# Transformer layer with rotary multi-query attention and top-two expert feed-forward

A Trainium2 kernel in raw Bass, and a series of changes to it. Each change is traced through the code, then its result is given.

The kernel runs eight batches of 512 tokens through layer norm, causal attention with 16 query heads over one key head, and a feed-forward stage with two experts per token. In the attention loop PE writes score banks into S[n % 3], DVE takes row maxima from them, and the maxima return by DMA as rows 96 to 99 of QQ, so that one matmul yields shifted scores for Exp. DVE splits queries and keys into high and low parts, ACT evacuates PSUM, Pool does the cosine products and the reciprocal square roots, and SP issues most DMAs. KK and QQ are doubled by batch parity, and counting semaphores with thresholds that grow with the batch order the hand-overs of the loop. A router then fills expert lists, and blocks of 128 listed rows pass through the experts and are added to xres.

## The inputs

The reference program's inputs, by name, type and shape:

~~~text
L0_attn_x: float32 [8, 512, 256]
L0_attn_Wq: float32 [256, 256]
L0_attn_bq: float32 [256]
L0_attn_Wk: float32 [256, 16]
L0_attn_bk: float32 [16]
L0_attn_Wv: float32 [256, 16]
L0_attn_bv: float32 [16]
L0_attn_Wo: float32 [256, 256]
L0_attn_bo: float32 [256]
L0_ffn_W1: float32 [8, 256, 1024]
L0_ffn_b1: float32 [8, 1024]
L0_ffn_W2: float32 [8, 1024, 256]
L0_ffn_b2: float32 [8, 256]
L0_ffn_Wr: float32 [256, 8]
L0_ffn_br: float32 [8]
~~~

## The kernel

This version passes the check below. Parts that the changes do not touch are left out, as marked.

~~~python
from contextlib import ExitStack
import numpy as np
import concourse.bass as bass
from concourse import mybir
F32 = mybir.dt.float32
F32R = mybir.dt.float32r
BF16 = mybir.dt.bfloat16
I32 = mybir.dt.int32
ALU = mybir.AluOpType
ACT = mybir.ActivationFunctionType
AX = mybir.AxisListType
P = 128
B, T, D = 8, 512, 256
H, HD = 16, 16
QT = T // P
KD = D // P
NT = B * QT
N = B * T
E, F = 8, 1024
KF = F // P
EPS = 1e-5
QSCALE = HD ** -0.5
PAIRS = H // 2
GROUPS = H // 4
BIG = -1e38
S_BANKS = 4 + 8 + 16 + 16
HALF_BANKS = S_BANKS // 2
T_BANKS = 10
MAX_BLOCKS = (2 * N + E * (P - 1)) // P
LIST_ROWS = E * (N // P) + 1
PAD = 2 * N
WE = KD * F + KF * D
NBIAS = E * KF + KD + 1
EARLY = 1
PREP = 15
ROUTE = 32
R_SCORES, R_MASKS, R_DIFF, R_RANK = 1, 20, 21, 25
TABLE, ROWS_AT, IDS_AT = 24, 12, 17
C_ID, C_MA, C_MB, C_REV, C_BASE, C_CNT, C_BLK, C_COL, C_IDS = (
    0, 128, 129, 130, 138, 146, 178, 178 + MAX_BLOCKS, 179 + MAX_BLOCKS)
C_END = C_IDS + 2 * QT
CB_ID, CB_S, CB_T, CB_U, CB_ONE, CB_END = 0, 128, 256, 384, 512, 640
def constants():
    row = np.arange(P)
    c = np.zeros((P, C_END), np.float32)
    c[:, C_ID:C_ID + P] = np.eye(P)
    c[:96, C_MA] = (row[:96] % 32) < 16
    c[:96, C_MB] = (row[:96] % 32) >= 16
    c[96:100, C_MA] = [1, 0, 1, 0]
    c[96:100, C_MB] = [0, 1, 0, 1]
    c[:, C_REV:C_REV + E] = E - np.arange(E)
    c[:, C_BASE:C_BASE + E] = N * np.arange(E)
    c[:, C_CNT:C_CNT + N // P] = P * np.arange(N // P)
    c[:, C_BLK:C_BLK + MAX_BLOCKS] = np.arange(MAX_BLOCKS)
    c[:, C_COL] = row
    c[:, C_IDS:C_END] = row[:, None] + (N * np.arange(2)[:, None] + P * np.arange(QT) - T).reshape(1, -1)
    b = np.zeros((P, CB_END), np.float32)
    b[:, CB_ID:CB_ID + P] = np.eye(P)
    b[:, CB_S:CB_S + P] = np.where(row[None, :] > row[:, None], BIG, 0)
    b[:, CB_T:CB_T + P] = np.where(row[:, None] > row[None, :], BIG, 0)
    b[:, CB_U:CB_U + P] = row[:, None] < row[None, :]
    b[:, CB_ONE:CB_ONE + P] = 1
    half = HD // 2
    theta = np.float32(10000.0) ** (-np.arange(half, dtype=np.float32) / np.float32(half))
    freqs = np.arange(T, dtype=np.float32)[:, None] * theta[None, :].astype(np.float32)
    cos, sin = np.cos(freqs).astype(np.float32).T, np.sin(freqs).astype(np.float32).T
    rope = np.zeros((P, 2, T), np.float32)
    for r in range(P):
        d = r % HD
        if d < half:
            rope[r, 0] = cos[d]
            rope[r, 1] = -sin[d] if d < half // 2 else sin[d]
        else:
            rope[r, 0] = 1
    return c, b, rope
def rotation():
    q = HD // 4
    return [i + q if i % HD < q else i - q if i % HD < 2 * q else i for i in range(32)]
def layer(nc, x, Wq, bq, Wk, bk, Wv, bv, Wo, bo, W1, b1, W2, b2, Wr, br, const, constb, rope, out):
    xn2_dram = nc.dram_tensor("xn2_rows", (N, D), F32, kind="Internal").ap()
    list_dram = nc.dram_tensor("expert_lists", (LIST_ROWS * P, 1), I32, kind="Internal").ap()
    y_dram = nc.dram_tensor("expert_rows", (2 * N, D), F32, kind="Internal").ap()
    with ExitStack() as ctx:
        def sem(name):
            return ctx.enter_context(nc.semaphore(name))
        def sb(name, shape, dt=F32, stack=ctx):
            return stack.enter_context(nc.sbuf_tensor(name, shape, dt))
        S = [ctx.enter_context(nc.psum_tensor(f"S{i}", [P, 512], F32)) for i in range(3)]
        TT = [ctx.enter_context(nc.psum_tensor(f"T{i}", [P, 512], F32)) for i in range(2)]
        PV = ctx.enter_context(nc.psum_tensor("PV", [P, 512], F32))
        M = [ctx.enter_context(nc.psum_tensor(f"M{i}", [P, 512], F32)) for i in range(2)]
        Y = [PV, S[2]]
# ... lines 93 to 104 left out
        W = sb("W", [P, E, WE], F32, ffn)
# ... lines 106 to 126 left out
        st = [sb(f"st{i}", [P, QT, 6]) for i in range(2)]
        mv = [sb(f"mv{i}", [P, QT, 2]) for i in range(2)]
        veps = [sb(f"veps{i}", [P, QT]) for i in range(2)]
        rstd = [sb(f"rstd{i}", [P, QT]) for i in range(2)]
        xh = [sb(f"xh{i}", [P, QT, D]) for i in range(2)]
        xT = [sb(f"xT{i}", [P, KD, T]) for i in range(2)]
        qraw = sb("qraw", [P, 3, T])
        qrot = sb("qrot", [P, 3, T])
        qhi = sb("qhi", [P, 2, T], F32R)
        qlo = sb("qlo", [P, 2, T], F32R)
        khl = sb("khl", [P, T], F32R)
        KK = [[sb(f"K{p}{s}", [P, T], F32R) for s in range(2)] for p in range(2)]
        QQ = [sb(f"Q{p}", [P, PAIRS, T], F32R) for p in range(2)]
        Va = [sb(f"V{p}", [P, QT, 32]) for p in range(2)]
        nmax = sb("nmax", [P, QT, H])
        nsplit = sb("nsplit", [P, QT, 2 * H], F32R)
        mT = sb("mT", [2 * H, T], F32R)
        prob = sb("prob", [P, T_BANKS, 512])
        oT = sb("oT", [P, GROUPS, T])
        rden = sb("rden", [P, QT, H])
        on = sb("on", [P, QT, D])
        oT2 = sb("oT2", [P, KD, T])
        sc = sb("sc", [P, QT, E])
        tmp = sb("tmp", [P, QT, E])
        oh = sb("oh", [P, 2, QT, E])
# ... lines 152 to 190 left out
        xh_s = [sem("xh_ln1"), sem("xh_ln2")]
        xt_full = [sem("xt_full_ln1"), sem("xt_full_ln2")]
        xt_sb = [sem("xt_sb_ln1"), sem("xt_sb_ln2")]
        bo_added = sem("bo_added")
        qkv_full = sem("qkv_full")
        qkv_sb = sem("qkv_sb")
        shuffled = sem("shuffled")
        cos_mul = sem("cos_mul")
        sin_mul = sem("sin_mul")
        roped = sem("roped")
        hi_s = sem("hi_s")
        klo_s = sem("klo_s")
        ka_s = sem("ka_s")
        split_s = sem("split_s")
        stack_in = [sem("stack_in0"), sem("stack_in1")]
        s_full = sem("s_full")
        s_max = sem("s_max")
        nsplit_s = sem("nsplit_s")
        mt_full = sem("mt_full")
        mt_sb = sem("mt_sb")
        m_in = sem("m_in")
        t_full = sem("t_full")
        exps = sem("exps")
        v_full = sem("v_full")
        v_sb = sem("v_sb")
        pv_full = sem("pv_full")
# ... lines 217 to 253 left out
        NSETUP = 20
        S_SLOTS = 27
# ... lines 256 to 265 left out
        def half_banks(t):
            for qt, nh in ((0, 4), (1, 2), (2, 1), (3, 1)):
                for h in range(8 * t, 8 * t + 8, nh):
                    yield qt, h, nh
        PARTS = ((0, 1), (2, 0), (1, 1))
        BANKS = [*half_banks(0), *half_banks(1)]
        def banks_of(g, k):
            if g == 0:
                return range(0)
            at = T_BANKS * (g - 1) + k
            return range(min(S_BANKS, S_BANKS * at // S_SLOTS), min(S_BANKS, S_BANKS * (at + 1) // S_SLOTS))
        def blocks(eng, body):
            body(0, 0, True)
            body(1, 1, True)
            with eng.Fori(1, (MAX_BLOCKS - 1) // 2) as j:
                body(2 * j, 0, True)
                body(2 * j + 1, 1, True)
            body(MAX_BLOCKS - 1, 0, False)
        def settle(eng, at):
            if not isinstance(at, int):
                eng.sem_inc(settled, 1)
# ... lines 287 to 289 left out
        def _(sp):
            def load(dst, src):
                sp.dma_start(dst, src).then_inc(setup_in, 16)
            for b in range(B):
                if b == 2:
# ... lines 295 to 310 left out
                if b >= 2:
                    sp.wait_ge(x_in[b % 2], 16 * (b // 2))
                sp.dma_start(xres[:, QT * b:QT * b + QT, :],
                             x[b].rearrange("(i p) d -> p i d", p=P)).then_inc(x_in[b % 2], 16)
            sp.wait_ge(prep, 1)
            sp.dma_start(list_dram.rearrange("(p n) a -> p (n a)", p=P), padrows[:, :]).then_inc(list_init, 16)
            def weights(e):
                sp.dma_start(W[:, e, 0:KD * F].rearrange("p (k n) -> p k n", k=KD),
                             W1[e].rearrange("(k p) n -> p k n", p=P)).then_inc(weights_in[e], 16)
                sp.dma_start(W[:, e, KD * F:WE].rearrange("p (k n) -> p k n", k=KF),
                             W2[e].rearrange("(k p) n -> p k n", p=P)).then_inc(weights_in[e], 16)
            def stack(b, par, t):
                sp.wait_ge(split_s, 3 * b + (1 if t == 0 else 3))
                for g in range(4):
                    pair = 4 * t + g
                    for part, src in ((0, qhi), (1, qhi), (2, qlo)):
                        sp.dma_start(QQ[par][32 * part:32 * part + 32, pair, :].bitcast(F32),
                                     src[32 * g:32 * g + 32, t, :].bitcast(F32)).then_inc(stack_in[t], 16)
            def prologue():
                stack(0, 0, 0)
                stack(0, 0, 1)
                maxima_in(0, 0)
                for e in range(EARLY):
                    weights(e)
                sp.dma_start(b2b[:, :, :], b2.partition_broadcast(P)).then_inc(weights_in[0], 16)
            def maxima_in(b, par):
                sp.wait_ge(mt_sb, b + 1)
                for part in range(2):
                    for one in range(2):
                        at = H * part + one
                        sp.dma_start(QQ[par][96 + 2 * part + one:97 + 2 * part + one, :, :].bitcast(F32),
                                     mT[at:at + H - 1:2, :].bitcast(F32)).then_inc(m_in, 16)
            def step(s, par, a, d, _):
                if a:
# ... lines 345 to 350 left out
            def store(b):
                sp.wait_ge(xh_s[1], QT * b + QT)
                sp.dma_start(xn2_dram[bass.ds(T * b, T), :].rearrange("(i p) d -> p i d", p=P),
                             xh[1][:, :, :]).then_inc(xn2_out, 16)
            steps(sp, prologue, step, lambda: store(B - 1))
            sp.wait_ge(table, TABLE)
            sp.wait_ge(xn2_out, 16 * B)
            for e in range(EARLY, E):
                weights(e)
            for e in range(E):
                sp.wait_ge(weights_in[e], 48 if e == 0 else 32)
                sp.sem_inc(weights_ready, 1)
            for i in range(2):
                sp.wait_ge(scat[i], 16 * ((MAX_BLOCKS + 1 - i) // 2))
            sp.wait_ge(f2_full, MAX_BLOCKS)
            yv = y_dram.rearrange("(c i p) d -> p c i d", p=P, c=2)
            for b in range(B):
# ... lines 368 to 371 left out
            for b in range(B):
                sp.wait_ge(sum_s, QT * b + QT)
                sp.dma_start(out[b].rearrange("(i p) d -> p i d", p=P),
                             xres[:, QT * b:QT * b + QT, :]).then_inc(out_done, 16)
            sp.wait_ge(out_done, 16 * B)
        @block.gpsimd
        def _(pool):
            def rsqrt(n, b):
                pool.wait_ge(eps_in[n], b + 1)
                pool.tensor_tensor(rstd[n][:, :], veps[n][:, :], minus_half[:, :], ALU.pow).then_inc(rstd_s[n], 1)
            def rope_one(b, i, t, rows):
                pool.wait_ge(shuffled, 3 * b + i + 1)
                raw = qraw[0:rows, t, :]
                pool.tensor_tensor(raw, raw, ropes[0:rows, 0, :], ALU.mult).then_inc(cos_mul, 1)
            def rope_all(b):
                rope_one(b, 0, 0, P)
                rope_one(b, 1, 2, 96)
                rope_one(b, 2, 1, P)
            def add_bo(b):
                pool.wait_ge(xh_s[0], QT * b + QT)
                xb = xres[:, bass.ds(QT * b, QT), :]
                pool.tensor_tensor(xb, xb, bob[:, :].unsqueeze(1).broadcast_to([P, QT, D]),
                                   ALU.add).then_inc(bo_added, 1)
            def scatter_ids(b):
                pool.wait_ge(route, ROUTE * b + ROUTE)
                settle(pool, b)
                for c in range(2):
                    for i in range(QT):
                        pool.indirect_dma_start(
                            out=list_dram[:, :], out_offset=bass.IndirectOffsetOnAxis(ap=pos[:, c, i:i + 1], axis=0),
                            in_=idi[:, c, i:i + 1], in_offset=None).then_inc(listed, 16)
            def prologue():
                pool.wait_ge(prep, 2)
                rsqrt(0, 0)
                pool.wait_ge(setup_in, 16 * NSETUP)
                rsqrt(0, 1)
                rope_all(0)
                add_bo(0)
                pool.wait_ge(list_init, 16)
            def step(s, par, a, d, ln):
                if a:
                    rope_all(s + 1)
                    add_bo(s + 1)
                if d:
                    rsqrt(1, s - 1)
# ... lines 417 to 420 left out
            def last():
                rsqrt(1, B - 1)
                scatter_ids(B - 1)
# ... lines 424 to 426 left out
            pool.indirect_dma_start(
                out=ids_r[:, :], out_offset=None, in_=list_dram.rearrange("(r n) a -> r (n a)", n=P),
                in_offset=bass.IndirectOffsetOnAxis(ap=rowi[0:MAX_BLOCKS, 0:1], axis=0)).then_inc(rows_in, 16)
            pool.wait_ge(table, TABLE)
            pool.wait_ge(xn2_out, 16 * B)
# ... lines 432 to 465 left out
        def _(act):
            def evac_xT(n, b, k):
                act.wait_ge(xt_full[n], KD * b + k + 1)
                if n == 0 and not (isinstance(b, int) and b == 0):
                    act.wait_ge(qkv_full, 3 * b)
                if n == 1 and not (isinstance(b, int) and b == 0):
                    act.wait_ge(sc_full, b)
                act.activation(xT[n][:, k, :], M[1 - k if n == 0 else k][:, :], ACT.Copy).then_inc(xt_sb[n], 1)
# ... lines 474 to 490 left out
            def exp_bank(s, g, k):
                stage = 0 if k < 4 else 1 if k < 8 else 2
                act.wait_ge(t_full, GROUPS * T_BANKS * s + T_BANKS * g + k + 1)
                if not (isinstance(s, int) and s == 0 and g == 0):
                    act.wait_ge(pv_full, 3 * GROUPS * s + 3 * g + stage - 2)
                act.activation(prob[:, k, :], TT[k % 2][:, :], ACT.Exp).then_inc(exps, 1)
            def evac_oT(s, g):
                act.wait_ge(pv_full, 3 * GROUPS * s + 3 * g + 3)
                if not (isinstance(s, int) and s == 0):
                    act.wait_ge(otr_full, QT * s)
                act.activation(oT[:, g, :], PV[:, :], ACT.Copy).then_inc(ot_sb, 1)
            def evac_oTT(b, k):
                act.wait_ge(ott_full, KD * b + k + 1)
                if not (isinstance(b, int) and b == 0):
                    act.wait_ge(wo_full, 2 * b)
                act.activation(oT2[:, k, :], M[k][:, :], ACT.Copy).then_inc(ott_sb, 1)
            def gate_exp(b):
                act.wait_ge(route, ROUTE * b + R_DIFF)
                act.activation(gex[:, :], gex[:, :], ACT.Exp).then_inc(gexp, 1)
            def prologue():
                act.wait_ge(prep, PREP)
                for k in range(KD):
                    evac_xT(0, 0, k)
                for i in range(3):
                    evac_qkv(0, i)
                evac_v(0, 0)
                evac_mT(0)
            def evac_mT(b):
                act.wait_ge(mt_full, b + 1)
                if not (isinstance(b, int) and b == 0):
                    act.wait_ge(m_in, 64 * b)
                act.activation(mT[:, :], M[0][0:2 * H, :], ACT.Copy).then_inc(mt_sb, 1)
# ... lines 523 to 546 left out
            def last():
                for k in range(KD):
                    evac_oTT(B - 1, k)
                for k in range(KD):
                    evac_xT(1, B - 1, k)
                gate_exp(B - 1)
            steps(act, prologue, step, last)
            def evac_xgT(t, par):
                act.wait_ge(xgt_full, t + 1)
                if not (isinstance(t, int) and t < 2):
                    act.wait_ge(f1_full, 2 * t - 2)
                act.activation(xgT[par][:, :, :], M[0][:, 0:D].rearrange("p (k n) -> p k n", k=KD),
                               ACT.Copy).then_inc(xgt_sb, 1)
            def evac_h1(t):
                act.wait_ge(f1_full, 2 * t + 2)
                if not (isinstance(t, int) and t == 0):
                    act.wait_ge(htr_full, 2 * t)
                act.activation(hs[:, 512:1024], S[1][:, :], ACT.Copy).then_inc(hs1, 1)
# ... lines 565 to 578 left out
        def _(dve):
            def tile_of(b, i):
                return xres[:, bass.ds(QT * b + i, 1), :].rearrange("p a d -> p (a d)")
            def ln_stats(n, b, par):
                for i in range(QT):
                    if n == 0 and i == 0:
                        dve.wait_ge(x_in[par], 8 * (b - par) + 16)
                        settle(dve, b)
                    if n == 1 and i % 2 == 0:
                        dve.wait_ge(x2_s, 2 * b + i // 2 + 1)
                        settle(dve, b)
                    dve.bn_stats(st[n][:, i, :], tile_of(b, i)).then_inc(stats[n], 1)
                for i in range(QT):
                    dve.wait_ge(stats[n], QT * b + i + 1)
                    settle(dve, b)
                    dve.bn_aggr(mv[n][:, i, :], st[n][:, i, :]).then_inc(aggr[n], 1)
                dve.wait_ge(aggr[n], QT * b + QT)
                dve.tensor_scalar(veps[n][:, :], mv[n][:, :, 1], EPS, None, ALU.add).then_inc(eps_in[n], 1)
            def ln_apply(n, b):
                dve.wait_ge(rstd_s[n], b + 1)
                if not (isinstance(b, int) and b == 0):
                    dve.wait_ge(xt_full[n], KD * b)
                    if n == 1:
                        dve.wait_ge(xn2_out, 16 * b)
                for i in range(QT):
                    dve.tensor_scalar(xh[n][:, i, :], tile_of(b, i),
                                      mv[n][:, i, 0:1], rstd[n][:, i:i + 1], ALU.subtract, ALU.mult)\
                       .then_inc(xh_s[n], 1)
            def shuffle_one(b, i, t):
                dve.wait_ge(qkv_sb, 3 * b + i + 1)
                settle(dve, b)
                dve.stream_shuffle(qrot[:, t, :], qraw[:, t, :], ROT).then_inc(shuffled, 1)
            def sin_one(b, i, t, rows):
                dve.wait_ge(shuffled, 3 * b + i + 1)
                rot = qrot[0:rows, t, :]
                dve.tensor_tensor(rot, rot, ropes[0:rows, 1, :], ALU.mult).then_inc(sin_mul, 1)
            def add_one(b, i, t, rows):
                dve.wait_ge(cos_mul, 3 * b + i + 1)
                dve.wait_ge(sin_mul, 3 * b + i + 1)
                dve.tensor_tensor(qraw[0:rows, t, :], qraw[0:rows, t, :], qrot[0:rows, t, :],
                                  ALU.add).then_inc(roped, 1)
            def heads_of(b, par):
                shuffle_one(b, 0, 0)
                sin_one(b, 0, 0, P)
                shuffle_one(b, 1, 2)
                sin_one(b, 1, 2, 96)
                add_one(b, 0, 0, P)
                split_q(b, 0, 0)
                add_one(b, 1, 2, 96)
                split_k(b, par)
                shuffle_one(b, 2, 1)
                sin_one(b, 2, 1, P)
                add_one(b, 2, 1, P)
                split_q(b, 2, 1)
            def split_q(b, i, t):
                dve.wait_ge(roped, 3 * b + i + 1)
                if not (isinstance(b, int) and b == 0):
                    dve.wait_ge(stack_in[t], 16 * 12 * b)
                dve.tensor_copy(qhi[:, t, :], qraw[:, t, :]).then_inc(hi_s, 1)
                dve.wait_ge(hi_s, 3 * b + i + 1)
                dve.tensor_tensor(qlo[:, t, :], qraw[:, t, :], qhi[:, t, :].bitcast(F32),
                                  ALU.subtract).then_inc(split_s, 1)
            def split_k(b, par):
                dve.wait_ge(roped, 3 * b + 2)
                dve.tensor_copy(khl[0:96, :], qraw[0:96, 2, :]).then_inc(hi_s, 1)
                dve.wait_ge(hi_s, 3 * b + 2)
                dve.tensor_tensor(khl[32:64, :], qraw[32:64, 2, :], khl[32:64, :].bitcast(F32),
                                  ALU.subtract).then_inc(klo_s, 1)
                dve.wait_ge(klo_s, b + 1)
                if not (isinstance(b, int) and b < 2):
                    dve.wait_ge(t_full, GROUPS * T_BANKS * (b - 1))
                dve.tensor_scalar(KK[par][0][:, :], khl[:, :].bitcast(F32), cst[:, C_MA:C_MA + 1], None,
                                  ALU.mult).then_inc(ka_s, 1)
                dve.tensor_scalar(KK[par][1][:, :], khl[:, :].bitcast(F32), cst[:, C_MB:C_MB + 1], None,
                                  ALU.mult).then_inc(split_s, 1)
            def maxima(b, n):
                qt, h, nh = BANKS[n]
                w = P * (qt + 1)
                dve.wait_ge(s_full, S_BANKS * b + n + 1)
                dve.tensor_reduce(nmax[:, qt, h:h + nh], S[n % 3][:, 0:nh * w].rearrange("p (h w) -> p h w", h=nh),
                                  AX.X, ALU.max, negate=True).then_inc(s_max, 1)
            def split_maxima(b):
                dve.wait_ge(s_max, S_BANKS * b + S_BANKS)
                if not (isinstance(b, int) and b == 0):
                    dve.wait_ge(mt_full, b)
                dve.tensor_copy(nsplit[:, :, 0:H], nmax[:, :, :]).then_inc(nsplit_s, 1)
                dve.wait_ge(nsplit_s, 2 * b + 1)
                dve.tensor_tensor(nsplit[:, :, H:2 * H], nmax[:, :, :], nsplit[:, :, 0:H].bitcast(F32),
                                  ALU.subtract).then_inc(nsplit_s, 1)
            def normalise(b, i):
                bank = M[i % 2][:, :].rearrange("p (h w) -> p h w", w=32)
                dve.wait_ge(otr_full, QT * b + i + 1)
                dve.reciprocal(rden[:, i, :], bank[:, :, HD]).then_inc(rden_s, 1)
                dve.wait_ge(rden_s, QT * b + i + 1)
                if not (isinstance(b, int) and b == 0):
                    dve.wait_ge(ott_full, KD * b)
                dve.tensor_tensor(on[:, i, :].rearrange("p (h d) -> p h d", d=HD), bank[:, :, 0:HD],
                                  rden[:, i, :].unsqueeze(2).broadcast_to([P, H, HD]), ALU.mult).then_inc(on_s, 1)
            def residual(b, u):
                dve.wait_ge(wo_full, 2 * b + u + 1)
                dve.wait_ge(bo_added, b + 1)
                two = xres[:, bass.ds(QT * b + 2 * u, 2), :]
                dve.tensor_tensor(two, M[u][:, :].rearrange("p (i d) -> p i d", i=2), two, ALU.add)\
                   .then_inc(x2_s, 1)
            def over_experts(ap):
                return ap.unsqueeze(2).broadcast_to([P, QT, E])
            def over_tiles(at):
                return cst[:, at:at + E].unsqueeze(1).broadcast_to([P, QT, E])
            def after(b, n):
                dve.wait_ge(route, ROUTE * b + n)
            def route_first(b):
# ... lines 690 to 696 left out
                after(b, 3)
                dve.tensor_tensor(tmp[:, :, :], tmp[:, :, :], over_tiles(C_REV), ALU.mult).then_inc(route, 1)
            def route_first_end(b):
                after(b, 4)
                dve.tensor_reduce(first[:, :], tmp[:, :, :], AX.X, ALU.max).then_inc(route, 1)
                after(b, 5)
                dve.tensor_tensor(oh[:, 0, :, :], tmp[:, :, :], over_experts(first[:, :]), ALU.is_equal)\
                   .then_inc(route, 1)
            def route_second(b):
                after(b, 6)
                dve.scalar_tensor_tensor(out=tmp[:, :, :], in0=oh[:, 0, :, :], scalar=-3e38, in1=sc[:, :, :],
                                         op0=ALU.mult, op1=ALU.add).then_inc(route, 1)
                after(b, 7)
                dve.tensor_reduce(top[:, 1, :], tmp[:, :, :], AX.X, ALU.max).then_inc(route, 1)
                after(b, 8)
                dve.tensor_tensor(tmp[:, :, :], tmp[:, :, :], over_experts(top[:, 1, :]), ALU.is_equal).then_inc(route, 1)
                after(b, 9)
                dve.tensor_tensor(tmp[:, :, :], tmp[:, :, :], over_tiles(C_REV), ALU.mult).then_inc(route, 1)
            def route_second_end(b):
                after(b, 10)
# ... lines 717 to 721 left out
                dve.tensor_tensor(tmp[:, :, :], oh[:, 0, :, :], oh[:, 1, :, :], ALU.add).then_inc(route, 1)
            def route_counts(b):
                after(b, 13)
                if not (isinstance(b, int) and b == 0):
                    dve.wait_ge(rank_full, b)
                dve.tensor_copy(maskb[:, :, :], tmp[:, :, :]).then_inc(route, 1)
                for i in range(QT):
                    if i:
                        after(b, 14 + i)
                    dve.tensor_tensor(cum[:, i + 1, :], cum[:, i, :], tmp[:, i, :], ALU.add).then_inc(route, 1)
                after(b, 18)
                dve.tensor_copy(cumb[:, :, :], cum[:, 0:QT, :]).then_inc(route, 1)
                after(b, 19)
                dve.tensor_copy(cum[:, 0, :], cum[:, QT, :]).then_inc(route, 1)
                if not (isinstance(b, int) and b == 0):
                    dve.wait_ge(gexp, b)
                dve.tensor_tensor(gex[:, :], top[:, 1, :], top[:, 0, :], ALU.subtract).then_inc(route, 1)
            def route_gates(b):
                dve.wait_ge(gexp, b + 1)
                dve.tensor_scalar(gsum[:, :], gex[:, :], 1.0, None, ALU.add).then_inc(route, 1)
                after(b, 22)
                dve.reciprocal(gate[:, 0, bass.ds(QT * b, QT)], gsum[:, :]).then_inc(route, 1)
                after(b, 23)
                dve.tensor_tensor(gate[:, 1, bass.ds(QT * b, QT)], gex[:, :], gate[:, 0, bass.ds(QT * b, QT)],
                                  ALU.mult).then_inc(route, 1)
            def route_places(b):
                dve.wait_ge(rank_full, b + 1)
                dve.tensor_tensor(rank[:, :, :], M[1][:, 0:QT * E].rearrange("p (i e) -> p i e", e=E),
                                  over_tiles(C_BASE), ALU.add).then_inc(route, 1)
                for c in range(2):
                    after(b, 25 + 2 * c)
                    dve.tensor_tensor(tmp[:, :, :], oh[:, c, :, :], rank[:, :, :], ALU.mult).then_inc(route, 1)
                    after(b, 26 + 2 * c)
                    dve.tensor_reduce(posf[:, c, :], tmp[:, :, :], AX.X, ALU.add).then_inc(route, 1)
# ... lines 756 to 758 left out
                dve.tensor_copy(pos[:, :, :], posf[:, :, :]).then_inc(route, 1)
                dve.tensor_scalar(idf[:, :, :], idf[:, :, :], float(T), None, ALU.add).then_inc(route, 1)
                after(b, 31)
                dve.tensor_copy(idi[:, :, :], idf[:, :, :]).then_inc(route, 1)
            def prologue():
                dve.memset(padrows[:, :], PAD).then_inc(prep, 1)
                dve.memset(minus_half[:, :], -0.5).then_inc(prep, 1)
                dve.memset(ones[:, :], 1.0).then_inc(prep, 1)
                for v in Va:
                    dve.memset(v[:, :, HD:32], 1.0).then_inc(prep, 1)
                dve.memset(zeros8[:, :], 0.0).then_inc(prep, 1)
                dve.memset(cum[:, 0, :], 0.0).then_inc(prep, 1)
                dve.wait_ge(prep, 3)
                dve.tensor_copy(khl[96:128, :], ones[96:128, :]).then_inc(prep, 1)
                ln_stats(0, 0, 0)
                ln_apply(0, 0)
                dve.wait_ge(setup_in, 16 * NSETUP)
                dve.tensor_copy(cstb[:, :], prob[:, 0:2, :].rearrange("p a n -> p (a n)")[:, 0:CB_END])\
                   .then_inc(prep, 1)
                dve.tensor_copy(wkv[:, :, 0:96].rearrange("p k (r d) -> p k r d", d=HD),
                                wkv1[:, :, 0:HD].unsqueeze(2).broadcast_to([P, KD, 6, HD])).then_inc(prep, 1)
                dve.tensor_copy(wkv[:, :, 96:128].rearrange("p k (r d) -> p k r d", d=HD),
                                wkv1[:, :, HD:2 * HD].unsqueeze(2).broadcast_to([P, KD, 2, HD])).then_inc(prep, 1)
                dve.tensor_copy(idf[:, :, :], cst[:, C_IDS:C_END].rearrange("p (c i) -> p c i", c=2)).then_inc(prep, 1)
                dve.wait_ge(bias_row, 1)
                at = E * KF
                dve.tensor_copy(biasT[:, 0:at], M[0][:, 0:at]).then_inc(prep, 1)
                dve.tensor_scalar(biasT[:, at:at + KD], M[0][:, at:at + KD], QSCALE, None, ALU.mult).then_inc(prep, 1)
                dve.tensor_copy(biasT[:, at + KD:NBIAS], M[0][:, at + KD:NBIAS]).then_inc(prep, 1)
                ln_stats(0, 1, 1)
                heads_of(0, 0)
                ln_apply(0, 1)
                for n in range(S_BANKS):
                    maxima(0, n)
                split_maxima(0)
            def step(s, par, a, d, ln):
                if a:
                    heads_of(s + 1, 1 - par)
                if d:
                    for i in range(QT):
                        normalise(s - 1, i)
                for g in range(1, GROUPS):
                    for k in range(T_BANKS):
# ... lines 802 to 847 left out
            ROT = rotation()
            steps(dve, prologue, step, last)
            def did(n):
                dve.wait_ge(table, n)
# ... lines 852 to 863 left out
            did(5)
            dve.tensor_scalar(lec[:, :], ends[:, :], cst[:, C_COL:C_COL + 1], None, ALU.is_le).then_inc(table, 1)
            did(6)
            dve.tensor_reduce(colv[:, 0:1], lec[:, :], AX.X, ALU.add).then_inc(table, 1)
            dve.tensor_tensor(lecn[:, :], lec[:, :], nblk[:, :], ALU.mult).then_inc(table, 1)
            did(8)
            dve.tensor_reduce(colv[:, 1:2], lecn[:, :], AX.X, ALU.add).then_inc(table, 1)
            did(9)
            dve.scalar_tensor_tensor(out=colv[:, 2:3], in0=colv[:, 0:1], scalar=float(N // P),
                                     in1=cst[:, C_COL:C_COL + 1], op0=ALU.mult, op1=ALU.add).then_inc(table, 1)
            did(10)
            dve.tensor_tensor(colv[:, 3:4], colv[:, 2:3], colv[:, 1:2], ALU.subtract).then_inc(table, 1)
            did(11)
            dve.tensor_scalar(rowi[:, :], colv[:, 3:4], float(LIST_ROWS - 1), None, ALU.min).then_inc(table, 1)
            dve.tensor_tensor(le[:, :, :], ends[:, :].unsqueeze(1).broadcast_to([P, MAX_BLOCKS, E]),
                              cst[:, C_BLK:C_BLK + MAX_BLOCKS].unsqueeze(2).broadcast_to([P, MAX_BLOCKS, E]),
# ... lines 880 to 882 left out
            did(14)
            dve.tensor_scalar(blk_f[:, :], blk_f[:, :], float(E - 1), None, ALU.min).then_inc(table, 1)
            did(15)
            dve.tensor_copy(blk_expert[:, :], blk_f[:, :]).then_inc(table, 1)
            dve.wait_ge(rows_in, 16)
            dve.tensor_copy(ids_f[:, :], ids_r[:, :]).then_inc(table, 1)
            dve.wait_ge(slots_full, 1)
            dve.tensor_copy(sl_f[:, :], M[1][:, 0:MAX_BLOCKS]).then_inc(table, 1)
            did(18)
            dve.tensor_copy(slots[:, :], sl_f[:, :]).then_inc(table, 1)
            for n in (19, 21):
                did(n)
                dve.tensor_scalar(sl_g[:, :], sl_f[:, :], float(N), -float(N), ALU.is_ge, ALU.mult).then_inc(table, 1)
                did(n + 1)
                dve.tensor_tensor(sl_f[:, :], sl_f[:, :], sl_g[:, :], ALU.add).then_inc(table, 1)
# ... lines 898 to 900 left out
            def evac_h0(t):
                dve.wait_ge(f1_full, 2 * t + 1)
                if not (isinstance(t, int) and t == 0):
                    dve.wait_ge(htr_full, 2 * t)
                dve.tensor_copy(hs[:, 0:512], S[0][:, :]).then_inc(hs0, 1)
# ... lines 906 to 923 left out
            for b in range(B):
                dve.wait_ge(y_in[b], 32)
                yb = W[:, b // 2, 2048 * (b % 2):2048 * (b % 2) + 2048].rearrange("p (c i d) -> p c i d", c=2, d=D)
                for c, done in ((0, half_sum), (1, sum_s)):
                    for i in range(QT):
# ... lines 929 to 931 left out
                        dve.scalar_tensor_tensor(out=xres[:, t, :], in0=yb[:, c, i, :], scalar=gate[:, c, t:t + 1],
                                                 in1=xres[:, t, :], op0=ALU.mult, op1=ALU.add).then_inc(done, 1)
        @block.tensor
        def _(pe):
            def transposes(dst, srcs, width, done):
                for i, src in enumerate(srcs):
                    last = pe.transpose(dst[:, width * i:width * i + width], src, ident)
                last.then_inc(done, 1)
            def xT_of(n, b, k):
                pe.wait_ge(xh_s[n], QT * b + QT)
                if n == 1:
                    if k == 0:
                        pe.wait_ge(x2_s, 2 * b + 1)
                    else:
                        pe.wait_ge(x2_s, 2 * b + 2)
                    bank = M[k]
                else:
                    if isinstance(b, int) and b == 0:
                        pe.wait_ge(prep, PREP)
                    elif k == 0:
                        pe.wait_ge(v_sb, 2 * b)
                    else:
                        pe.wait_ge(mt_sb, b)
                    bank = M[1 - k]
                transposes(bank, [xh[n][:, i, P * k:P * k + P] for i in range(QT)], P, xt_full[n])
# ... lines 957 to 977 left out
                    last.then_inc(v_full, 1)
            def scores_bank(b, par, n):
                qt, h0, nh = BANKS[n]
                if n == 0:
                    pe.wait_ge(split_s, 3 * b + 2)
                if n % HALF_BANKS == 0:
                    pe.wait_ge(stack_in[n // HALF_BANKS], 16 * 12 * b + 16 * 12)
                if not (isinstance(b, int) and b == 0 and n < 3):
                    pe.wait_ge(s_max, S_BANKS * b + n - (1 if n < 2 else 2))
                w = P * (qt + 1)
                for i in range(nh):
                    h = h0 + i
                    pe.matmul(S[n % 3][:, w * i:w * i + w], QQ[par][0:96, h // 2, P * qt:P * qt + P],
                              KK[par][h % 2][0:96, 0:w], start=True, stop=True)
                    last = pe.matmul(S[n % 3][:, w * i + P * qt:w * i + w], identb, cstb[:, CB_S:CB_S + P],
                                     start=False, stop=True, skip_group_check=True)
                last.then_inc(s_full, 1)
            def max_rows(b):
                pe.wait_ge(nsplit_s, 2 * b + 2)
                pe.wait_ge(v_sb, 2 * b + 1)
                for i in range(QT):
                    last = pe.transpose(M[0][0:2 * H, P * i:P * i + P], nsplit[:, i, :].bitcast(F32), ident)
                last.then_inc(mt_full, 1)
            def soft_part(par, bank, at, h, kt):
                w = T - P * kt
                pe.matmul(bank[:, at:at + w], KK[par][h % 2][0:100, P * kt:P * kt + P],
                          QQ[par][0:100, h // 2, P * kt:T], start=True, stop=True)
                return pe.matmul(bank[:, at:at + P], identb, cstb[:, CB_T:CB_T + P],
                                 start=False, stop=True, skip_group_check=True)
            def soft_bank(s, par, g, k):
                n = T_BANKS * g + k
                if not (isinstance(s, int) and s == 0 and n < 2):
                    pe.wait_ge(exps, GROUPS * T_BANKS * s + n - 1)
                bank = TT[k % 2]
                if k < 4:
                    last = soft_part(par, bank, 0, 4 * g + k, 0)
                elif k < 8:
                    soft_part(par, bank, 0, 4 * g + k - 4, 1)
                    last = soft_part(par, bank, 3 * P, 4 * g + k - 4, 3)
                else:
                    soft_part(par, bank, 0, 4 * g + 2 * (k - 8), 2)
                    last = soft_part(par, bank, 2 * P, 4 * g + 2 * (k - 8) + 1, 2)
                last.then_inc(t_full, 1)
# ... lines 1021 to 1041 left out
            def heads_back(b, k):
                pe.wait_ge(on_s, QT * b + QT)
                transposes(M[k], [on[:, i, P * k:P * k + P] for i in range(QT)], P, ott_full)
# ... lines 1045 to 1052 left out
            def router(b):
                pe.wait_ge(xt_sb[1], KD * b + 2)
                for i in range(QT):
                    for k in range(KD):
                        last = pe.matmul(M[0][:, E * i:E * i + E], xT[1][:, k, P * i:P * i + P], wr[:, k, :],
                                         start=(k == 0), stop=(k == KD - 1))
                last.then_inc(sc_full, 1)
            def ranks(b):
                pe.wait_ge(route, ROUTE * b + R_MASKS)
                pe.matmul(M[1][:, 0:QT * E], cstb[:, CB_U:CB_U + P], maskb[:, :, :].rearrange("p i e -> p (i e)"),
                          start=True, stop=False)
                pe.matmul(M[1][:, 0:QT * E], cstb[:, CB_ONE:CB_ONE + P], cumb[:, :, :].rearrange("p i e -> p (i e)"),
                          start=False, stop=True).then_inc(rank_full, 1)
            def prologue():
                pe.wait_ge(setup_in, 16 * NSETUP)
                pe.transpose(M[0][:, 0:NBIAS], brow[:, :], ident[0:NBIAS, 0:NBIAS]).then_inc(bias_row, 1)
                xT_of(0, 0, 0)
                xT_of(0, 0, 1)
                for i in range(3):
                    project(0, i)
                v_rows(0, False)
                for n in range(S_BANKS):
                    scores_bank(0, 0, n)
                max_rows(0)
            def step(s, par, a, d, _):
                pe.wait_ge(m_in, 64 * s + 64)
                def before(i):
                    if a:
# ... lines 1081 to 1136 left out
            pe.wait_ge(table, IDS_AT)
            pe.transpose(M[1][:, 0:MAX_BLOCKS], ids_f[:, :], ident[0:MAX_BLOCKS, 0:MAX_BLOCKS]).then_inc(slots_full, 1)
            pe.wait_ge(table, TABLE)
            def block_xT(t, par):
                pe.wait_ge(gath[par], 8 * (t - par) + 16)
                if not (isinstance(t, int) and t == 0):
                    pe.wait_ge(xgt_sb, t)
                transposes(M[0], [xg[par][:, P * k:P * k + P] for k in range(KD)], P, xgt_full)
# ... lines 1145 to 1156 left out
            def hidden_T(t):
                for c in range(2):
                    pe.wait_ge((hs0, hs1)[c], t + 1)
                    if not (isinstance(t, int) and t == 0):
                        pe.wait_ge(z_s, 2 * t)
                    transposes(TT[c], [hs[:, P * k:P * k + P] for k in range(4 * c, 4 * c + 4)], P, htr_full)
# ... lines 1163 to 1184 left out
_INS = ["L0_attn_x", "L0_attn_Wq", "L0_attn_bq", "L0_attn_Wk", "L0_attn_bk", "L0_attn_Wv", "L0_attn_bv",
        "L0_attn_Wo", "L0_attn_bo", "L0_ffn_W1", "L0_ffn_b1", "L0_ffn_W2", "L0_ffn_b2", "L0_ffn_Wr", "L0_ffn_br"]
def kernel(**inputs):
# ... lines 1188 to 1195 left out
    for name, a in named:
        arrays[f"in_{name}"] = a
        args.append(nc.dram_tensor(f"in_{name}", a.shape, _mybir.dt.from_np(a.dtype), kind="ExternalInput").ap())
    args.append(nc.dram_tensor("out", (B, T, D), _mybir.dt.float32, kind="ExternalOutput").ap())
# ... lines 1200 to 1203 left out
~~~

## The check

Each version is built for the chip and then run in the instruction-level simulator with its race detector on. The run must end, and the outputs must be finite and agree with the reference within bounds. A version can fail by a data race (a PSUM bank conflict among them), a semaphore race, a deadlock, NaN or inf, wrong values, a read of memory that it has not written, or a refusal by the build. The simulator fills memory that was never written with NaN and refuses most reads of bytes that still belong to an earlier tile.

## Change 1, to the kernel above

~~~diff
--- before.py
+++ after.py
@@ -36,8 +36,8 @@
 ROUTE = 32
 R_SCORES, R_MASKS, R_DIFF, R_RANK = 1, 20, 21, 25
 TABLE, ROWS_AT, IDS_AT = 24, 12, 17
-C_ID, C_MA, C_MB, C_REV, C_BASE, C_CNT, C_BLK, C_COL, C_IDS = (
-    0, 128, 129, 130, 138, 146, 178, 178 + MAX_BLOCKS, 179 + MAX_BLOCKS)
+C_ID, C_MA, C_MB, C_SA, C_SB, C_REV, C_BASE, C_CNT, C_BLK, C_COL, C_IDS = (
+    0, 128, 129, 130, 131, 132, 140, 148, 180, 180 + MAX_BLOCKS, 181 + MAX_BLOCKS)
 C_END = C_IDS + 2 * QT
 CB_ID, CB_S, CB_T, CB_U, CB_ONE, CB_END = 0, 128, 256, 384, 512, 640
 def constants():
@@ -136,6 +136,7 @@
         qlo = sb("qlo", [P, 2, T], F32R)
         khl = sb("khl", [P, T], F32R)
         KK = [[sb(f"K{p}{s}", [P, T], F32R) for s in range(2)] for p in range(2)]
+        KS = [sb(f"KS{s}", [P, T], F32R) for s in range(2)]
         QQ = [sb(f"Q{p}", [P, PAIRS, T], F32R) for p in range(2)]
         Va = [sb(f"V{p}", [P, QT, 32]) for p in range(2)]
         nmax = sb("nmax", [P, QT, H])
@@ -200,7 +201,9 @@
         roped = sem("roped")
         hi_s = sem("hi_s")
         klo_s = sem("klo_s")
+        ks_s = sem("ks_s")
         ka_s = sem("ka_s")
+        q_zero = sem("q_zero")
         split_s = sem("split_s")
         stack_in = [sem("stack_in0"), sem("stack_in1")]
         s_full = sem("s_full")
@@ -329,6 +332,7 @@
             def prologue():
                 stack(0, 0, 0)
                 stack(0, 0, 1)
+                sp.wait_ge(q_zero, 2)
                 maxima_in(0, 0)
                 for e in range(EARLY):
                     weights(e)
@@ -401,6 +405,9 @@
                             out=list_dram[:, :], out_offset=bass.IndirectOffsetOnAxis(ap=pos[:, c, i:i + 1], axis=0),
                             in_=idi[:, c, i:i + 1], in_offset=None).then_inc(listed, 16)
             def prologue():
+                for i, q in enumerate(QQ):
+                    pool.memset(q[96:128, :, :].bitcast(F32), 0.0).then_inc(q_zero, 1)
+                    pool.wait_ge(q_zero, i + 1)
                 pool.wait_ge(prep, 2)
                 rsqrt(0, 0)
                 pool.wait_ge(setup_in, 16 * NSETUP)
@@ -647,6 +654,9 @@
                 dve.wait_ge(klo_s, b + 1)
                 if not (isinstance(b, int) and b < 2):
                     dve.wait_ge(t_full, GROUPS * T_BANKS * (b - 1))
+                for one in range(2):
+                    dve.tensor_scalar(KS[one][:, :], khl[:, :].bitcast(F32), cst[:, C_SA + one:C_SA + one + 1], None,
+                                      ALU.mult).then_inc(ks_s, 1)
                 dve.tensor_scalar(KK[par][0][:, :], khl[:, :].bitcast(F32), cst[:, C_MA:C_MA + 1], None,
                                   ALU.mult).then_inc(ka_s, 1)
                 dve.tensor_scalar(KK[par][1][:, :], khl[:, :].bitcast(F32), cst[:, C_MB:C_MB + 1], None,
@@ -987,8 +997,8 @@
                 w = P * (qt + 1)
                 for i in range(nh):
                     h = h0 + i
-                    pe.matmul(S[n % 3][:, w * i:w * i + w], QQ[par][0:96, h // 2, P * qt:P * qt + P],
-                              KK[par][h % 2][0:96, 0:w], start=True, stop=True)
+                    pe.matmul(S[n % 3][:, w * i:w * i + w], QQ[par][:, h // 2, P * qt:P * qt + P],
+                              KS[h % 2][:, 0:w], start=True, stop=True)
                     last = pe.matmul(S[n % 3][:, w * i + P * qt:w * i + w], identb, cstb[:, CB_S:CB_S + P],
                                      start=False, stop=True, skip_group_check=True)
                 last.then_inc(s_full, 1)
@@ -1000,8 +1010,8 @@
                 last.then_inc(mt_full, 1)
             def soft_part(par, bank, at, h, kt):
                 w = T - P * kt
-                pe.matmul(bank[:, at:at + w], KK[par][h % 2][0:100, P * kt:P * kt + P],
-                          QQ[par][0:100, h // 2, P * kt:T], start=True, stop=True)
+                pe.matmul(bank[:, at:at + w], KK[par][h % 2][:, P * kt:P * kt + P],
+                          QQ[par][:, h // 2, P * kt:T], start=True, stop=True)
                 return pe.matmul(bank[:, at:at + P], identb, cstb[:, CB_T:CB_T + P],
                                  start=False, stop=True, skip_group_check=True)
             def soft_bank(s, par, g, k):
@@ -1065,6 +1075,7 @@
                           start=False, stop=True).then_inc(rank_full, 1)
             def prologue():
                 pe.wait_ge(setup_in, 16 * NSETUP)
+                pe.wait_ge(q_zero, 2)
                 pe.transpose(M[0][:, 0:NBIAS], brow[:, :], ident[0:NBIAS, 0:NBIAS]).then_inc(bias_row, 1)
                 xT_of(0, 0, 0)
                 xT_of(0, 0, 1)
~~~

The change adds constant columns C_SA and C_SB, builds score keys KS from them, zeroes rows 96 to 127 of QQ, and widens the score and softmax matmuls to all partitions. Two things are to be checked: whether the contents of C_SA and C_SB give maxima that keep the softmax right, and whether rows 96 to 127 of QQ are written and ordered before every read.

`c = np.zeros((P, C_END), np.float32)` clears every column, and the printed fills leave columns 130 and 131, C_SA and C_SB, at 0. KS is khl times 0, so a score bank holds 0 on visible keys and BIG on masked ones. Every row sees its own key, so all maxima and mT are 0. soft_part takes its scores from KK, and Exp sees them unshifted. Normalising by the ones in Va cancels any shift of a row. The shift serves range alone: with q and k of unit scale, 16 products times QSCALE = 0.25 spread by 1, and fp32 exp overflows near 88.

Each memset adds 1 to q_zero. PE waits for 2 before its first transpose, SP before maxima_in(0, 0) writes rows 96 to 99; stack ends at row 95. Later writes follow mt_sb, which follows all 44 score banks, and step waits `m_in, 64 * s + 64`. KK is 0 on rows 100 to 127. KS precedes the split_s increment on VectorE, strict FIFO by the Trainium skill's page "PSUM — Partial Sum Buffer". split_k(b + 1) rewrites KS after the projection of batch b + 1, whose xT_of(0, b + 1, 1) waits for mt_sb at b + 1 and so for batch b's 44 score banks. Every read is ordered.

Verdict: it passes the check.

Result: the version passed the check.

## Change 2, on top of change 1

~~~diff
--- before.py
+++ after.py
@@ -46,6 +46,7 @@
     c[:, C_ID:C_ID + P] = np.eye(P)
     c[:96, C_MA] = (row[:96] % 32) < 16
     c[:96, C_MB] = (row[:96] % 32) >= 16
+    c[:, C_SA:C_SB + 1] = c[:, C_MA:C_MB + 1]
     c[96:100, C_MA] = [1, 0, 1, 0]
     c[96:100, C_MB] = [0, 1, 0, 1]
     c[:, C_REV:C_REV + E] = E - np.arange(E)
@@ -997,8 +998,8 @@
                 w = P * (qt + 1)
                 for i in range(nh):
                     h = h0 + i
-                    pe.matmul(S[n % 3][:, w * i:w * i + w], QQ[par][:, h // 2, P * qt:P * qt + P],
-                              KS[h % 2][:, 0:w], start=True, stop=True)
+                    pe.matmul(S[n % 3][:, w * i:w * i + w], QQ[par][0:96, h // 2, P * qt:P * qt + P],
+                              KK[par][h % 2][0:96, 0:w], start=True, stop=True)
                     last = pe.matmul(S[n % 3][:, w * i + P * qt:w * i + w], identb, cstb[:, CB_S:CB_S + P],
                                      start=False, stop=True, skip_group_check=True)
                 last.then_inc(s_full, 1)
~~~

The change fills C_SA and C_SB from C_MA and C_MB and makes scores_bank read rows 0 to 95 of QQ and KK[par] instead of all rows of QQ and KS. Two things are to be checked: whether KK[par] is complete when scores_bank reads it and is kept until its last read, and whether split_k's writes to KS are ordered across batches.

split_k writes KK[par][0] and then KK[par][1], and the second write carries the increment that, after split_q(b, 0, 0), brings split_s to 3 * b + 2. scores_bank waits for that count at n == 0. VectorE is strict FIFO by the Trainium skill's page "TensorE: Matmul & The Clock Gate", so KK[par][0] is complete too. The next writer of the same parity, split_k(b + 2), waits for t_full at 40 * (b + 1), which counts all 40 soft banks of batch b. Those come after the batch's 44 score banks, because PE's step waits for m_in, which follows mt_sb, max_rows and s_max. KK[par] lives through its last read.

KS is written in split_k, and scores_bank has ceased to read it. Its writes for batch b + 1 stand behind `dve.wait_ge(klo_s, b + 1)`, now a threshold of b + 2, met by an instruction queued behind batch b's KS writes on the same FIFO. They are ordered. soft_part still reads 128 rows: QQ is zeroed on rows 96 to 127 behind q_zero at 2, and KK is 0 on rows 100 to 127.

Verdict: it passes the check.

Result: the version passed the check.

## Change 3, to the kernel above

~~~diff
--- before.py
+++ after.py
@@ -655,7 +655,7 @@
                 qt, h, nh = BANKS[n]
                 w = P * (qt + 1)
                 dve.wait_ge(s_full, S_BANKS * b + n + 1)
-                dve.tensor_reduce(nmax[:, qt, h:h + nh], S[n % 3][:, 0:nh * w].rearrange("p (h w) -> p h w", h=nh),
+                dve.tensor_reduce(nmax[:, qt, h:h + nh], S[n % 2][:, 0:nh * w].rearrange("p (h w) -> p h w", h=nh),
                                   AX.X, ALU.max, negate=True).then_inc(s_max, 1)
             def split_maxima(b):
                 dve.wait_ge(s_max, S_BANKS * b + S_BANKS)
@@ -731,7 +731,6 @@
                     dve.tensor_tensor(cum[:, i + 1, :], cum[:, i, :], tmp[:, i, :], ALU.add).then_inc(route, 1)
                 after(b, 18)
                 dve.tensor_copy(cumb[:, :, :], cum[:, 0:QT, :]).then_inc(route, 1)
-                after(b, 19)
                 dve.tensor_copy(cum[:, 0, :], cum[:, QT, :]).then_inc(route, 1)
                 if not (isinstance(b, int) and b == 0):
                     dve.wait_ge(gexp, b)
@@ -773,8 +772,6 @@
                 ln_stats(0, 0, 0)
                 ln_apply(0, 0)
                 dve.wait_ge(setup_in, 16 * NSETUP)
-                dve.tensor_copy(cstb[:, :], prob[:, 0:2, :].rearrange("p a n -> p (a n)")[:, 0:CB_END])\
-                   .then_inc(prep, 1)
                 dve.tensor_copy(wkv[:, :, 0:96].rearrange("p k (r d) -> p k r d", d=HD),
                                 wkv1[:, :, 0:HD].unsqueeze(2).broadcast_to([P, KD, 6, HD])).then_inc(prep, 1)
                 dve.tensor_copy(wkv[:, :, 96:128].rearrange("p k (r d) -> p k r d", d=HD),
@@ -786,7 +783,12 @@
                 dve.tensor_scalar(biasT[:, at:at + KD], M[0][:, at:at + KD], QSCALE, None, ALU.mult).then_inc(prep, 1)
                 dve.tensor_copy(biasT[:, at + KD:NBIAS], M[0][:, at + KD:NBIAS]).then_inc(prep, 1)
                 ln_stats(0, 1, 1)
-                heads_of(0, 0)
+                shuffle_one(0, 0, 0)
+                shuffle_one(0, 1, 2)
+                shuffle_one(0, 2, 1)
+                split_q(0, 0, 0)
+                split_k(0, 0)
+                split_q(0, 2, 1)
                 ln_apply(0, 1)
                 for n in range(S_BANKS):
                     maxima(0, n)
~~~

The change makes maxima read S[n % 2], drops after(b, 19), removes the copy into cstb with its prep increment, and replaces heads_of(0, 0) by its shuffle and split calls alone. Two things are to be checked: whether cstb is written and prep reaches PREP, and whether roped reaches the counts that split_q and split_k await in the first batch.

The DVE prologue raises prep by seven memsets (padrows, minus_half, ones, two Va, zeros8, cum), then khl for 8, two wkv copies for 10, idf for 11 and three biasT writes for 14. The removed copy wrote cstb and carried one more; PREP is 15. ACT's prologue opens with `act.wait_ge(prep, PREP)`, and PE's xT_of(0, 0, 0) waits for the same count. Both stop at 14, ahead of project and evac_qkv.

DVE gets past bias_row, which PE raises earlier, and past ln_stats(0, 1, 1). In shuffle_one(0, 0, 0) it waits for qkv_sb at 1, the evacuated projection. That needs PE and ACT, they need prep at 15, and DVE has no increment left to give. Pool waits for shuffled at 1 and SP for split_s at 1, both from DVE. The circle is closed.

At the second place, add_one raises roped, and the new sequence never calls it, while split_q and split_k await 1, 2 and 3. That block, S[n % 2] against PE's S[n % 3], and the dropped after(b, 19) lie behind shuffle_one on DVE, so the missing fifteenth increment is met first.

Verdict: it deadlocks.

Result: the version deadlocked.

~~~text
DeadlockException: Deadlock detected!
simulate(): machine quiescent with 28 timeline(s) still parked — deadlock:
  core 0 I-2279: parked on SemWait { wait: SyncWait { sync_type: semaphore, id: 131, ant_name: Some("qkv_sb"), wait_mode: sem_ge_imm, wait_value: Some(1), wait_reg: None }, receive_overhead_ns: 7 }
  core 0 I-2281: parked on DeviceAcquire { device: Engine { engine: DVE, component: WAIT_STAGE }, role: OTHER, parts: DeviceParts { mask: 65535, mode: 0 } }
  core 0 I-2283: parked on DeviceAcquire { device: Engine { engine: DVE, component: WAIT_STAGE }, role: OTHER, parts: DeviceParts { mask: 65535, mode: 0 } }
  core 0 I-2285: parked on DeviceAcquire { device: Engine { engine: DVE, component: WAIT_STAGE }, role: OTHER, parts: DeviceParts { mask: 65535, mode: 0 } }
[cut]
~~~
